# A change to a kernel

A Trainium2 kernel in raw Bass. Each change is traced through the code before it is run; then its result is given, and at the end why.

## The inputs

From the reference program:

~~~python
kernel_name = 'mk_xattn_ffn_d1_seqx_r4_77ce2e'
~~~

The reference program's inputs, by name, type and shape:

~~~text
x: float32 [16, 128, 512]
ctx_1024: float32 [16, 128, 256]
L0_xattn_Wq: float32 [512, 512]
L0_xattn_bq: float32 [512]
L0_xattn_Wk: float32 [256, 512]
L0_xattn_bk: float32 [512]
L0_xattn_Wv: float32 [256, 512]
L0_xattn_bv: float32 [512]
L0_xattn_Wkv_dca: float32 [256, 1024]
L0_xattn_bkv_dca: float32 [1024]
L0_xattn_qn_w: float32 [32]
L0_xattn_qn_b: float32 [32]
L0_xattn_kn_w: float32 [32]
L0_xattn_kn_b: float32 [32]
L0_xattn_kn_dca_w: float32 [32]
L0_xattn_kn_dca_b: float32 [32]
L0_xattn_Wo: float32 [512, 512]
L0_xattn_bo: float32 [512]
L0_ffn_kernel: float32 [512, 512]
L0_ffn_bias: float32 [512]
~~~

## The kernel

This version passes the check below. Parts that the changes do not touch are left out, as marked.

~~~python
from contextlib import ExitStack
import numpy as np
import concourse.bass as bass
from concourse import mybir
FP32 = mybir.dt.float32
FP32R = mybir.dt.float32r
FP16 = mybir.dt.float16
BF16 = mybir.dt.bfloat16
I32 = mybir.dt.int32
ALU = mybir.AluOpType
ACT = mybir.ActivationFunctionType
AX = mybir.AxisListType
class Batch:
    def __init__(self, const, reg=None):
        self.const, self.reg = const, reg
        self.parity = const % 2
    def back(self, n):
        return Batch(self.const - n, self.reg)
    def has(self, n):
        return self.reg is not None or self.const >= n
    def first(self):
        return self.reg is None and self.const == 0
    def index(self):
        return self.const if self.reg is None else self.reg * 2 + self.const
    def scaled(self, n, k):
        if self.reg is None:
            return n * self.const + k
        return self.reg * (2 * n) + (n * self.const + k)
class Signal:
    def __init__(self, sem, per_batch=1, step=1):
        self.sem, self.n, self.step = sem, per_batch, step
    def of(self, batch, k=None):
        k = self.n if k is None else k
        return self.sem, batch.scaled(self.n * self.step, k * self.step)
class ParitySignal:
    def __init__(self, sems, step=16):
        self.sems, self.step = sems, step
    def sem(self, batch):
        return self.sems[batch.parity]
    def of(self, batch):
        return self.sems[batch.parity], self.step * (batch.const // 2 + 1)
def xattn_ffn(nc, x, ctx, Wq, bq, Wk, bk, Wv, bv, Wkv_dca, bkv_dca, qn_w, qn_b, kn_w, kn_b,
              kn_dca_w, kn_dca_b, Wo, bo, ffn_kernel, ffn_bias, out, dca_scratch, stack_scratch):
    B, T, D = x.shape
    CD = ctx.shape[2]
    DCA = 16
    MAIN = ctx.shape[1] - DCA
    H = 16
    HD = D // H
    P = 128
    XC, YC = D // P, CD // P
    G = 4
    HG = H // G
    VW = 2 * HD + 2
    SCALE = float(HD) ** -0.5
    LN_EPS, HEAD_EPS = 1e-5, 1e-6
    QMAX = 127.0
    TINY = 1e-30
    ROUND = 1.5 * 2.0 ** 23
    EXPONENT = 0x7F800000
    with ExitStack() as stack:
        def sb(name, shape, dt=FP32):
            return stack.enter_context(nc.sbuf_tensor(name, shape, dt))
        def signal(name, per_batch=1, step=1):
            return Signal(stack.enter_context(nc.semaphore(name)), per_batch, step)
        def parity_signal(name, step=16):
            return ParitySignal([stack.enter_context(nc.semaphore(f"{name}{p}")) for p in range(2)], step)
        bank = [stack.enter_context(nc.psum_tensor(f"bank{i}", [P, 512], FP32)) for i in range(8)]
        ident = sb("ident", [P, P])
# ... lines 70 to 82 left out
        bias_parts = sb("bias_parts", [3 * H, 3, HD], BF16)
        bias_split = sb("bias_split", [P, 3, D], BF16)
        ones3 = sb("ones3", [P, P], BF16)
        norm_rows = sb("norm_rows", [1, 6, HG, HD])
        affine = sb("affine", [P, 6])
        norm_w = sb("norm_w", [P, 6, HD])
        bound = sb("bound", [P, 2])
# ... lines 90 to 108 left out
        kv_dca = sb("kv_dca", [P, 2, 2, D])
        dca_t, dca_sq = wd_raw[:, 0], wd_raw[:, 1]
        dca_n = dca_sq
        dca_ss, dca_small = sb("dca_ss", [P, 2, H]), sb("dca_small", [P, 6, 2, H])
# ... lines 113 to 120 left out
        q_t, k_t, f_z, f_y = (spent[0][:, i] for i in range(4))
        q_sq, k_sq, q_n, k_n = (spent[1][:, i] for i in range(4))
# ... lines 123 to 130 left out
        q_raw = sb("q_raw", [P, 2, D])
        probs = prob_store[:].rearrange("p a (h n) -> p a h n", n=P)
        k_raw = sb("k_raw", [P, 2, D])
        v_aug = sb("v_aug", [P, 2, H, VW])
        qk_ss, qk_small = sb("qk_ss", [P, 2, H]), sb("qk_small", [P, 6, 2, H])
        q_hi, q_lo = sb("q_hi", [P, XC, P], FP16), sb("q_lo", [P, XC, P], FP16)
        k_hi, k_lo = sb("k_hi", [P, XC, P], FP16), sb("k_lo", [P, XC, P], FP16)
        q_stack = sb("q_stack", [P, 2, HG, XC, P], FP16)
        k_stack = sb("k_stack", [P, 2, HG, XC, P], FP16)
# ... lines 140 to 171 left out
        xres_loaded = parity_signal("xres_loaded")
        x_loaded, y_loaded = parity_signal("x_loaded"), parity_signal("y_loaded")
        vdca_loaded = parity_signal("vdca_loaded")
        kstack_in, qstack_in = parity_signal("kstack_in", 64), parity_signal("qstack_in", 64)
        ln1_steps = signal("ln1_steps", 4)
        ln1_rstd, ln2_rstd = signal("ln1_rstd"), signal("ln2_rstd")
        xn_ready, xplus_ready = signal("xn_ready"), signal("xplus_ready")
# ... lines 179 to 189 left out
        qn_ready, kn_ready = signal("qn_ready"), signal("kn_ready")
        qhi_ready, khi_ready = signal("qhi_ready"), signal("khi_ready")
        qlo_ready, klo_ready = signal("qlo_ready"), signal("klo_ready")
        dcacols_ready = signal("dcacols_ready", 2)
        q_put, k_put = signal("q_put", 2, 16), signal("k_put", 2, 16)
        scores_ready = signal("scores_ready", G)
        max_ready = signal("max_ready", 2 * G)
        maxhi_ready, maxlo_ready = signal("maxhi_ready"), signal("maxlo_ready")
        maxP_ready, maxT_ready = signal("maxP_ready"), signal("maxT_ready")
        shifted_ready = signal("shifted_ready", G)
        probs_ready, pv_ready = signal("probs_ready", G), signal("pv_ready", G)
# ... lines 201 to 212 left out
        def stages(t, reg=None):
            found = []
            for ahead in (3, 2, 1, 0, -1, -2):
                c = t + ahead
                found.append(Batch(c, reg) if reg is not None or 0 <= c < B else None)
            return found
        def run(engine, step, setup=None):
            setup = setup or {}
            for t in range(-3, B + 2):
                if t in setup:
                    setup[t]()
                step(*stages(t))
        @block.sync
        def _(sp):
            def load(into, dst, src):
                sp.dma_start(dst, src).then_inc(into.sem, 16)
            def row(v, n=P):
                return v.rearrange("(a n) -> a n", a=1).to_broadcast([n, v.shape[0]])
            def chunked(w):
                return w.rearrange("(c p) n -> p c n", p=P)
# ... lines 233 to 246 left out
            sp.wait_ge(kvdca_copied.sem, 4)
            sp.dma_start(dca_scratch.rearrange("(j p) n -> p j n", p=P), kv_dca[:, :, 1]).then_inc(dca_stored.sem, 16)
            sp.wait_ge(dca_stored.sem, 16)
            dca_rows = dca_scratch.rearrange("(b r) n -> b r n", r=DCA)
            def spread(N, stack, which, parts, landed):
                for slot, part in enumerate(parts):
                    sp.dma_start(stack[HD * slot:HD * (slot + 1), N.parity].rearrange("p g c n -> p g (c n)"),
                                 stack_scratch[N.parity, which, part].rearrange("(g d) n -> d g n", d=HD)
                                 ).then_inc(landed.sem(N), 16)
            def flat(t):
                return t.rearrange("p c n -> p (c n)")
            def store(E):
                sp.wait_ge(*result_ready.of(E))
                sp.dma_start(out[E.index()], result).then_inc(stored.sem, 16)
            def step(L, A, N, Bt, C, D):
                if L is not None and L.has(2):
                    prev = L.back(2)
                    sp.wait_ge(*xn_ready.of(prev))
                    sp.dma_start(x_in[:, L.parity], x[L.index()]).then_inc(x_loaded.sem(L), 16)
                    sp.wait_ge(*yT_ready.of(prev))
                    sp.dma_start(y_in[:, L.parity], ctx[L.index()]).then_inc(y_loaded.sem(L), 16)
                if N is not None:
                    if N.first():
                        sp.wait_ge(kvdca_ready.sem, 2)
                    if N.has(2):
                        sp.wait_ge(*xplus_ready.of(N.back(2)))
                    sp.dma_start(x_res[N.parity], x[N.index()]).then_inc(xres_loaded.sem(N), 16)
                    put = stack_scratch[N.parity]
                    if N.has(2):
                        sp.wait_ge(*kstack_in.of(N.back(2)))
                        sp.wait_ge(*qstack_in.of(N.back(2)))
                    sp.wait_ge(*khi_ready.of(N))
                    sp.wait_ge(*dcacols_ready.of(N))
                    sp.dma_start(put[0, 0], flat(k_hi[:])).then_inc(k_put.sem, 16)
                    sp.wait_ge(*klo_ready.of(N))
                    sp.dma_start(put[0, 1], flat(k_lo[:])).then_inc(k_put.sem, 16)
                    sp.wait_ge(*qhi_ready.of(N))
                    sp.dma_start(put[1, 0], flat(q_hi[:])).then_inc(q_put.sem, 16)
                    sp.wait_ge(*qlo_ready.of(N))
                    sp.dma_start(put[1, 1], flat(q_lo[:])).then_inc(q_put.sem, 16)
                    if N.has(2):
                        sp.wait_ge(*shifted_ready.of(N.back(2)))
                    sp.wait_ge(*k_put.of(N))
                    spread(N, k_stack, 0, (0, 1, 0, 1), kstack_in)
                    sp.wait_ge(*q_put.of(N))
                    spread(N, q_stack, 1, (0, 0, 1, 1), qstack_in)
                if D is not None and D.has(1):
                    store(D.back(1))
                if A is not None:
                    if A.has(2):
                        sp.wait_ge(*pv_ready.of(A.back(2)))
                    sp.dma_start(v_aug[MAIN:P, A.parity, :, HD:2 * HD],
                                 dca_rows[A.index()].rearrange("p (h d) -> p h d", d=HD)
                                 ).then_inc(vdca_loaded.sem(A), 16)
# ... lines 301 to 305 left out
        def _(pool):
# ... lines 307 to 321 left out
            pool.wait_ge(pool_steps.sem, 6)
            g.memset(v_aug[0:MAIN, :, :, 2 * HD + 1:VW], 0.0).then_inc(tiles_made.sem, 1)
            g.memset(v_aug[0:MAIN, :, :, 2 * HD:2 * HD + 1], 1.0).then_inc(tiles_made.sem, 1)
            g.memset(minus_round[:], -ROUND).then_inc(tiles_made.sem, 1)
            g.memset(max_parts[:], 0.0).then_inc(tiles_made.sem, 1)
# ... lines 327 to 338 left out
            def blocks(t):
                return t.rearrange("p (c n) -> p c n", n=P)
            def setup_rows():
                pool.wait_ge(norms_in.sem, 16 * 6)
                g.tensor_copy(norm_rows[:], norm_w[0:1].unsqueeze(2).to_broadcast([1, 6, HG, HD])
                              ).then_inc(rows_made.sem, 1)
            def step(L, A, N, Bt, C, D):
                def centred():
                    if C is not None:
                        if C.first():
                            pool.wait_ge(ffn_quantised.sem, 2)
                            pool.wait_ge(wlo_ready.sem, 6)
                            pool.wait_ge(outb_ready.sem, 1)
                        pool.wait_ge(*ln2_steps.of(C, 4))
                        g.tensor_tensor(f_small[:, 6:7], f_small[:, 1:2], minus_half[:], ALU.pow
                                        ).then_inc(ln2_rstd.sem, 1)
                        if C.has(1):
                            pool.wait_ge(*frnd_ready.of(C.back(1)))
                        g.tensor_scalar(f_cent, x1[:, C.const % 4], f_small[:, 0:1], 1.0, ALU.add, ALU.mult
                                        ).then_inc(fcent_ready.sem, 1)
                def low(lo, n, hi, n_ready, hi_ready, put, done, keys):
                    pool.wait_ge(*n_ready.of(N))
                    pool.wait_ge(*hi_ready.of(N))
                    if N.has(1):
                        pool.wait_ge(*put.of(N.back(1)))
                    g.tensor_tensor(lo[:, :, 0:keys], blocks(n)[:, :, 0:keys], hi[:, :, 0:keys], ALU.subtract
                                    ).then_inc(done.sem, 1)
                def dca_columns():
                    if N.has(1):
                        pool.wait_ge(*k_put.of(N.back(1)))
                    cols = slice(DCA * N.index(), DCA * (N.index() + 1))
                    g.tensor_copy(k_hi[:, :, MAIN:P], kdca_hi[:, :, cols]).then_inc(dcacols_ready.sem, 1)
                    g.tensor_copy(k_lo[:, :, MAIN:P], kdca_lo[:, :, cols]).then_inc(dcacols_ready.sem, 1)
                def combine(gr):
                    pool.wait_ge(*seg_ready.of(Bt, gr + 1))
                    if Bt.has(1):
                        pool.wait_ge(*cT_ready.of(Bt.back(1)))
                    g.tensor_tensor(ctx_out[:, HG * gr:HG * (gr + 1)], seg_out[:, gr % 2, :, 0], seg_out[:, gr % 2, :, 1],
                                    ALU.add).then_inc(ctx_ready.sem, 1)
# ... lines 378 to 382 left out
                if N is not None:
                    if N.has(1):
                        dca_columns()
                    low(k_lo, k_n, k_hi, kn_ready, khi_ready, k_put, klo_ready, MAIN)
                    low(q_lo, q_n, q_hi, qn_ready, qhi_ready, q_put, qlo_ready, P)
                    if N.first():
                        for j in range(2):
                            pool.wait_ge(dcan_ready.sem, j + 1)
# ... lines 391 to 396 left out
                if Bt is not None:
# ... lines 398 to 400 left out
                    if Bt.has(1):
                        pool.wait_ge(*x1_ready.of(Bt.back(1)))
                    g.tensor_tensor(x_plus, x_res[Bt.parity], out_bias[:], ALU.add).then_inc(xplus_ready.sem, 1)
                centred()
                if D is not None:
# ... lines 406 to 437 left out
        def _(act):
            s = nc.scalar
            def copy(dst, src):
                return s.activation(dst, src, ACT.Copy)
            def load(into, dst, src):
                act.dma_start(dst, src).then_inc(into.sem, 16)
            def k_half(b):
                return b.rearrange("(h s d) -> h s d", s=2, d=HD)[:, 0]
# ... lines 446 to 476 left out
            def setup_heads():
                act.wait_ge(wo_in.sem, 16)
                copy(wo_hi[:], wo_raw[:]).then_inc(whi_ready.sem, 1)
                act.wait_ge(dcass_ready.sem, 1)
                s.activation(dca_small[:, 1], dca_small[:, 0], ACT.Ln).then_inc(dcaln_ready.sem, 1)
                act.wait_ge(dcaln_ready.sem, 1)
                s.activation(dca_small[:, 2], dca_small[:, 1], ACT.Exp, scale=-0.5).then_inc(dcaexp_ready.sem, 1)
            def setup_dca():
                for j in range(2):
                    act.wait_ge(dcaT_ready.sem, j + 1)
                    src = bank[4 + j][:, :]
                    s.activation(dca_n[:, j], src, ACT.Identity, bias=affine[:, 5:6], scale=affine[:, 4:5]
                                 ).then_inc(dcan_ready.sem, 1)
                    s.activation(kdca_hi[:, :, P * j:P * (j + 1)], src.rearrange("p (c n) -> p c n", n=P), ACT.Identity,
                                 bias=affine[:, 5:6], scale=affine[:, 4:5]).then_inc(dcahi_ready.sem, 1)
            def setup_ffn():
                act.wait_ge(fwide_ready.sem, 1)
                copy(fk_scale[:], bank[6][:, :]).then_inc(fkscale_ready.sem, 1)
                copy(fk_inv[:], bank[7][:, :]).then_inc(fkscale_ready.sem, 1)
            def step(L, A, N, Bt, C, D):
                def rsqrt(ln_at, exp_at, src, sig_in, ln_sig, exp_sig, batch, k):
                    act.wait_ge(*sig_in.of(batch, k))
                    s.activation(ln_at, src, ACT.Ln).then_inc(ln_sig.sem, 1)
                    act.wait_ge(*ln_sig.of(batch))
                    s.activation(exp_at, ln_at, ACT.Exp, scale=-0.5).then_inc(exp_sig.sem, 1)
                def flat(t):
                    return t.rearrange("p c n -> p (c n)")
                def expo(gr):
                    if Bt.first() and gr == 0:
                        act.wait_ge(pow2_ready.sem, 1)
                    act.wait_ge(*shifted_ready.of(Bt, gr + 1))
                    if gr >= 2:
                        act.wait_ge(*pv_ready.of(Bt, gr - 1))
                    elif Bt.has(1):
                        act.wait_ge(*pv_ready.of(Bt.back(1), gr + 3))
                    s.activation(flat(probs[:, gr % 2]), bank[4 + gr % 2][:, :], ACT.Exp,
                                 scale=exp_scale[:, 0:1]).then_inc(probs_ready.sem, 1)
                def normed(T_ready, bk, keys, first_col, n, n_ready, lo_done):
                    if N.first():
                        act.wait_ge(affine_ready.sem, 2)
                    act.wait_ge(*T_ready.of(N))
                    if N.has(1):
                        act.wait_ge(*lo_done.of(N.back(1)))
                    src = bank[bk][:, :].rearrange("p (c n) -> p c n", n=P)[:, :, 0:keys]
                    gain, shift = affine[:, first_col:first_col + 1], affine[:, first_col + 1:first_col + 2]
                    s.activation(n.rearrange("p (c n) -> p c n", n=P)[:, :, 0:keys], src, ACT.Identity, bias=shift,
                                 scale=gain).then_inc(n_ready.sem, 1)
                def high(hi, n, n_ready, keys, put, done):
                    act.wait_ge(*n_ready.of(N))
                    if N.has(1):
                        act.wait_ge(*put.of(N.back(1)))
                    copy(hi[:, :, 0:keys], n.rearrange("p (c n) -> p c n", n=P)[:, :, 0:keys]).then_inc(done.sem, 1)
                if N is not None:
# ... lines 530 to 533 left out
                    copy(v_aug[0:MAIN, N.parity, :, 0:HD],
                         bank[3][0:MAIN, :].rearrange("p (h d) -> p h d", d=HD)).then_inc(vaug_ready.sem, 1)
                if A is not None:
                    act.wait_ge(*yT_ready.of(A))
                    if A.has(1):
                        act.wait_ge(*v_ready.of(A.back(1)))
                    copy(flat(yT_hi[:]), bank[1][:, 0:CD]).then_inc(yhi_ready.sem, 1)
                    act.wait_ge(*xT_ready.of(A))
                    if A.has(1):
                        act.wait_ge(*q_ready.of(A.back(1)))
                    copy(flat(xT_hi[:]), bank[0][:, :]).then_inc(xhi_ready.sem, 1)
                if N is not None:
                    normed(kT_ready, 6, MAIN, 2, k_n, kn_ready, klo_ready)
# ... lines 547 to 551 left out
                        act.wait_ge(*shifted_ready.of(Bt.back(1)))
                    copy(maxT[:], bank[1][:, :].bitcast(BF16)[:, 0:P]).then_inc(maxT_ready.sem, 1)
                if N is not None:
                    high(q_hi, q_n, qn_ready, P, q_put, qhi_ready)
                    if N.first():
                        setup_dca()
                if A is not None:
                    act.wait_ge(*k_ready.of(A))
                    if A.has(2):
                        act.wait_ge(*kt_ready.of(A.back(2)))
                    copy(k_raw[0:MAIN, A.parity], bank[3][0:MAIN, :]).then_inc(kraw_ready.sem, 1)
                if Bt is not None:
                    expo(0)
                    expo(1)
                if A is not None:
                    act.wait_ge(*q_ready.of(A))
                    if A.has(2):
                        act.wait_ge(*qt_ready.of(A.back(2)))
                    copy(q_raw[:, A.parity], bank[2][:, :]).then_inc(qraw_ready.sem, 1)
                if A is not None:
                    act.wait_ge(*kraw_ready.of(A))
                    if A.first():
                        act.wait_ge(wlo_ready.sem, 4)
                    if A.has(1):
                        act.wait_ge(*kss_ready.of(A.back(1)))
                    s.activation(k_sq[0:MAIN], k_raw[0:MAIN, A.parity], ACT.Square).then_inc(ksq_ready.sem, 1)
                if Bt is not None:
                    expo(2)
# ... lines 580 to 586 left out
                if C is not None:
                    act.wait_ge(*fT_ready.of(C))
                    if C.has(1):
                        act.wait_ge(*ffn_ready.of(C.back(1)))
                    copy(flat(f_intT[:]), bank[1][:, :].bitcast(BF16)[:, 0:P * XC]).then_inc(fintT_ready.sem, 1)
                if A is not None:
                    act.wait_ge(*qraw_ready.of(A))
                    if A.has(1):
                        act.wait_ge(*qss_ready.of(A.back(1)))
                    s.activation(q_sq, q_raw[:, A.parity], ACT.Square).then_inc(qsq_ready.sem, 1)
                if D is not None:
                    act.wait_ge(*yrnd_ready.of(D))
# ... lines 599 to 607 left out
                if Bt is not None:
                    act.wait_ge(*cT_ready.of(Bt))
                    if Bt.has(1):
                        act.wait_ge(*attn_ready.of(Bt.back(1)))
                    copy(flat(cT_hi[:]), bank[6][:, :]).then_inc(chi_ready.sem, 1)
            run(act, step, {-2: setup_projections, -1: setup_heads, 0: setup_ffn})
        @block.vector
        def _(dve):
            v = nc.vector
            count = [0]
            def link(ins):
                count[0] += 1
                ins.then_inc(dve_steps.sem, 1)
                dve.wait_ge(dve_steps.sem, count[0])
            def grouped(ap):
                return ap.rearrange("p (h d) -> p h d", d=HD)
            def wide(ap):
                return ap.unsqueeze(2).to_broadcast([ap.shape[0], ap.shape[1], HD])
            def centre(heads, chunks, means, done):
                link(v.tensor_reduce(means, heads, AX.X, ALU.add))
                link(v.tensor_scalar(means, means, 1.0 / HD, None, ALU.mult))
                v.tensor_tensor(heads, heads, means.unsqueeze(3).to_broadcast([P, chunks, heads.shape[2], HD]),
                                ALU.subtract).then_inc(done.sem, 1)
            def k_heads(n):
                return wkv_raw[:, n].rearrange("p c (h s d) -> p c h s d", s=2, d=HD)[:, :, :, 0]
            def low_kv(n):
                for half, lo, hi in ((0, wk_lo, wk_hi), (1, wv_lo, wv_hi)):
                    dve.wait_ge(whi_ready.sem, 2 * n + half + 1)
                    v.tensor_tensor(lo[:].rearrange("p c (n h d) -> p n c h d", n=2, d=HD)[:, n],
                                    wkv_raw[:, n].rearrange("p c (h s d) -> p c h s d", s=2, d=HD)[:, :, :, half],
                                    hi[:].bitcast(FP32).rearrange("p c (n h d) -> p n c h d", n=2, d=HD)[:, n],
                                    ALU.subtract).then_inc(wlo_ready.sem, 1)
            def low_weights(k, lo, hi, src):
                dve.wait_ge(whi_ready.sem, k)
                v.tensor_tensor(lo[:], src, hi[:].bitcast(FP32), ALU.subtract).then_inc(wlo_ready.sem, 1)
            def setup_biases():
                dve.wait_ge(biases_in.sem, 64)
                link(v.tensor_reduce(bias_mean[:], bias_heads[:], AX.X, ALU.add))
                link(v.tensor_scalar(bias_mean[:], bias_mean[:], 1.0 / HD, None, ALU.mult))
                link(v.tensor_scalar(bias_heads[:], bias_heads[:], bias_mean[:, 0:1], None, ALU.subtract))
                for part in range(3):
                    cast = v.tensor_copy(bias_parts[:, part], bias_heads[:])
                    if part < 2:
                        link(cast)
                        link(v.tensor_tensor(bias_heads[:], bias_heads[:], bias_parts[:, part], ALU.subtract))
                    else:
                        cast.then_inc(bias_parted.sem, 1)
# ... lines 655 to 680 left out
            def setup_squares():
                dve.wait_ge(gcols_ready.sem, 1)
                v.tensor_scalar(affine[:, 0:2], bank[6][:, 0:2], pow2_inv[:, 0:1], None, ALU.mult
                                ).then_inc(affine_ready.sem, 1)
                v.tensor_scalar(affine[:, 2:6], bank[6][:, 2:6], pow2_inv[:, 1:2], None, ALU.mult
                                ).then_inc(affine_ready.sem, 1)
                dve.wait_ge(dcasq_ready.sem, 1)
                link(v.tensor_reduce(dca_ss[:], dca_sq.rearrange("p j (h d) -> p j h d", d=HD), AX.X, ALU.add))
                v.tensor_scalar(dca_small[:, 0], dca_ss[:], 1.0 / HD, HEAD_EPS, ALU.mult, ALU.add
                                ).then_inc(dcass_ready.sem, 1)
            def setup_dca():
                dve.wait_ge(dcaexp_ready.sem, 1)
                link(newton(1, dca_small[:, 0], dca_small[:, 2], dca_small[:, 3]))
                link(newton(2, dca_small[:, 3], dca_small[:, 2], dca_small[:, 4]))
                link(newton(3, dca_small[:, 4], dca_small[:, 2], dca_small[:, 5]))
                for j in range(2):
                    v.tensor_tensor(grouped(dca_t[:, j]), grouped(kv_dca[:, j, 0]), wide(dca_small[:, 5, j]), ALU.mult
                                    ).then_inc(dcat_ready.sem, 1)
            def setup_columns():
                dve.wait_ge(fk_in.sem, 16)
                v.tensor_reduce(fk_abs, fk_raw[:].rearrange("p c n -> p n c"), AX.X, ALU.max, apply_absolute_value=True
                                ).then_inc(fkabs_ready.sem, 1)
            def setup_maxima():
                dve.wait_ge(fkT_ready.sem, 1)
                link(v.tensor_reduce(fk_cols[:, 0], bank[7][:, :].rearrange("p (c n) -> p c n", n=P), AX.X, ALU.max))
                link(v.tensor_scalar(fk_cols[:, 0], fk_cols[:, 0], TINY, 1.0 / QMAX, ALU.max, ALU.mult))
                v.reciprocal(fk_cols[:, 1], fk_cols[:, 0]).then_inc(fcols_ready.sem, 1)
            def setup_values():
                dve.wait_ge(bvT_ready.sem, 1)
                link(v.tensor_copy(bv_cols[:], bank[7][:, 8:8 + 2 * XC]))
                v.tensor_tensor(bv_sum[:], bv_cols[:, 0:XC], bv_cols[:, XC:2 * XC], ALU.add
                                ).then_inc(bv_sum_ready.sem, 1)
            def setup_output():
                dve.wait_ge(outb_ready.sem, 1)
                dve.wait_ge(bo_in.sem, 16)
                v.tensor_tensor(out_bias[:], bank[7][:, :], bo_row[:], ALU.add).then_inc(out_bias_ready.sem, 1)
# ... lines 717 to 729 left out
            def chain(batch, steps, k, ins):
                ins.then_inc(steps.sem, 1)
                dve.wait_ge(*steps.of(batch, k))
            def newton(k, a, guess, out_at):
                if k == 1:
                    return v.scalar_tensor_tensor(out_at, guess, -0.5, a, ALU.mult, ALU.mult)
                if k == 2:
                    return v.tensor_tensor(out_at, a, guess, ALU.mult)
                return v.scalar_tensor_tensor(out_at, a, 1.5, guess, ALU.add, ALU.mult)
            def row_scale(b):
                return f_small[:, 12 + 2 * b.parity:13 + 2 * b.parity]
            def finish(E):
                dve.wait_ge(*u_ready.of(E))
                if E.has(1):
                    dve.wait_ge(*stored.of(E.back(1)))
                v.scalar_tensor_tensor(result, f_u, row_scale(E), x1[:, E.const % 4], ALU.mult, ALU.add
                                       ).then_inc(result_ready.sem, 1)
            def step(L, A, N, Bt, C, D):
                def maxima(gr):
                    b = N if gr < 2 else Bt
                    dve.wait_ge(*scores_ready.of(b, gr + 1))
                    if b.has(1):
                        dve.wait_ge(*maxlo_ready.of(b.back(1)))
                    s4 = bank[4 + gr % 2][:, :].rearrange("p (h n) -> p h n", n=P)
                    for seg, lo, hi in ((0, 0, MAIN), (1, MAIN, P)):
                        v.tensor_reduce(neg_max[:, HG * gr:HG * (gr + 1), seg], s4[:, :, lo:hi], AX.X, ALU.max,
                                        negate=True).then_inc(max_ready.sem, 1)
                def normalise(gr):
                    dve.wait_ge(*pv_ready.of(Bt, gr + 1))
                    pv = bank[6 + gr % 2][:, 0:HG * VW].rearrange("p (h n) -> p h n", n=VW)
                    v.reciprocal(rden[:, gr % 2], pv[:, :, 2 * HD:VW]).then_inc(rden_ready.sem, 1)
                    dve.wait_ge(*rden_ready.of(Bt, gr + 1))
                    if gr >= 2:
                        dve.wait_ge(*ctx_ready.of(Bt, gr - 1))
                    elif Bt.has(1):
                        dve.wait_ge(*ctx_ready.of(Bt.back(1), gr + 3))
                    v.tensor_tensor(seg_out[:, gr % 2], pv[:, :, 0:2 * HD].rearrange("p h (s d) -> p h s d", d=HD),
                                    rden[:, gr % 2].unsqueeze(3).to_broadcast([P, HG, 2, HD]), ALU.mult
                                    ).then_inc(seg_ready.sem, 1)
                def flat(t):
                    return t.rearrange("p c n -> p (c n)")
                def low_part(lo, hi, src, hi_ready, lo_used, batch, done):
                    dve.wait_ge(*hi_ready.of(batch))
                    if batch.has(1):
                        dve.wait_ge(*lo_used.of(batch.back(1)))
                    v.tensor_tensor(flat(lo[:]), src, flat(hi[:]).bitcast(FP32), ALU.subtract).then_inc(done.sem, 1)
                def sum_squares(n, rows, sq, sq_ready, done):
                    dve.wait_ge(*sq_ready.of(A))
                    if A.first():
                        dve.wait_ge(tiles_made.sem, 8)
                    if A.has(1):
                        dve.wait_ge(*head_steps.of(A.back(1), 1))
                    v.tensor_reduce(qk_ss[0:rows, n], grouped(sq[0:rows]), AX.X, ALU.add).then_inc(done.sem, 1)
                if N is not None:
                    dve.wait_ge(*qss_ready.of(N))
# ... lines 785 to 789 left out
                                                            ALU.mult, ALU.add))
                if C is not None:
                    low_part(cT_lo, cT_hi, bank[6][:, :], chi_ready, attn_ready, C, clo_ready)
                if N is not None:
                    dve.wait_ge(*head_exp.of(N))
                    newton(1, qk_small[:, 0], qk_small[:, 2], qk_small[:, 3]).then_inc(head_steps.sem, 1)
                    dve.wait_ge(*head_steps.of(N, 2))
                    newton(2, qk_small[:, 3], qk_small[:, 2], qk_small[:, 4]).then_inc(head_steps.sem, 1)
                    dve.wait_ge(*head_steps.of(N, 3))
                    newton(3, qk_small[:, 4], qk_small[:, 2], qk_small[:, 5]).then_inc(head_steps.sem, 1)
                    dve.wait_ge(*head_steps.of(N, 4))
                    if N.has(1):
                        dve.wait_ge(*kT_ready.of(N.back(1)))
                    v.tensor_tensor(grouped(k_t[0:MAIN]), grouped(k_raw[0:MAIN, N.parity]),
                                    wide(qk_small[0:MAIN, 5, 1]), ALU.mult).then_inc(kt_ready.sem, 1)
                    if N.has(1):
                        dve.wait_ge(*qT_ready.of(N.back(1)))
                    v.tensor_tensor(grouped(q_t), grouped(q_raw[:, N.parity]), wide(qk_small[:, 5, 0]), ALU.mult
                                    ).then_inc(qt_ready.sem, 1)
                    if N.first():
                        setup_dca()
# ... lines 811 to 817 left out
                if Bt is not None:
                    dve.wait_ge(*max_ready.of(Bt))
                    if Bt.has(1):
                        dve.wait_ge(*maxP_ready.of(Bt.back(1)))
                    v.tensor_copy(max_parts[:, 0:2 * H], flat(neg_max[:])).then_inc(maxhi_ready.sem, 1)
                    dve.wait_ge(*maxhi_ready.of(Bt))
                    v.tensor_tensor(max_parts[:, 2 * H:4 * H], flat(neg_max[:]), max_parts[:, 0:2 * H], ALU.subtract
                                    ).then_inc(maxlo_ready.sem, 1)
                    if Bt.first():
                        setup_output()
# ... lines 828 to 859 left out
                if L is not None:
                    dve.wait_ge(*x_loaded.of(L))
                    if L.has(1):
                        dve.wait_ge(*xn_ready.of(L.back(1)))
                    v.bn_stats(x_stat[:], x_in[:, L.parity]).then_inc(ln1_steps.sem, 1)
                if D is not None:
                    dve.wait_ge(*yscale_steps.of(D, 2))
# ... lines 867 to 896 left out
                        low_weights(6, wo_lo, wo_hi, wo_raw[:])
                if A is not None:
                    sum_squares(0, P, q_sq, qsq_ready, qss_ready)
                if N is not None:
                    maxima(0)
                    maxima(1)
            run(dve, step, {-2: setup_projections, -1: setup_squares, 0: setup_maxima})
            finish(Batch(B - 1))
        @block.tensor
        def _(pe):
            mm, tr = nc.tensor.matmul, nc.tensor.transpose
            def split_product(dst, xT_h, xT_l, w_h, w_l, chunks, bias, m):
                first = chunks[0] == 0
                if bias is not None and first:
                    mm(dst, ones3[:, 0:m], bias, start=True, stop=False)
                    first = False
                for c in chunks:
                    for a, w in ((xT_h, w_h), (xT_h, w_l), (xT_l, w_h)):
                        last = mm(dst, a[:, c, 0:m], w[:, c, :], start=first,
                                  stop=c == xT_h.shape[1] - 1 and a is xT_l)
                        first = False
                return last
# ... lines 919 to 937 left out
            def setup_columns():
                pe.wait_ge(rows_made.sem, 1)
                pe.wait_ge(kvdca_copied.sem, 4)
                for n in range(6):
                    last = mm(bank[6][:, n:n + 1], norm_rows[0:1, n].rearrange("a g d -> a (g d)"), ident[0:1, 0:1],
                              start=True, stop=True)
                last.then_inc(gcols_ready.sem, 1)
                pe.wait_ge(bv_in.sem, 16 * 3)
                tr(bank[7][:, 8:16], bv_rows[:], ident[0:8, 0:8]).then_inc(bvT_ready.sem, 1)
            def setup_dca():
                for j in range(2):
                    pe.wait_ge(dcat_ready.sem, j + 1)
                    for c in range(XC):
                        last = tr(bank[4 + j][:, P * c:P * (c + 1)], dca_t[:, j, P * c:P * (c + 1)], ident[:])
                    last.then_inc(dcaT_ready.sem, 1)
# ... lines 953 to 969 left out
                last.then_inc(outb_ready.sem, 1)
            def step(L, A, N, Bt, C, D):
                def scores(gr):
                    b = N if gr < 2 else Bt
                    if gr >= 2:
                        pe.wait_ge(*max_ready.of(b, 2 * (gr - 1)))
                    elif b.has(1):
                        pe.wait_ge(*probs_ready.of(b.back(1), gr + 3))
                    for h in range(HG):
                        last = mm(bank[4 + gr % 2][:, P * h:P * (h + 1)], q_stack[:, b.parity, h, gr],
                                  k_stack[:, b.parity, h, gr], start=True, stop=True)
                    last.then_inc(scores_ready.sem, 1)
                def shifted(gr):
                    if gr >= 2:
                        pe.wait_ge(*probs_ready.of(Bt, gr - 1))
                    for h in range(HG):
                        hh = HG * gr + h
                        at = bank[4 + gr % 2][:, P * h:P * (h + 1)]
                        mm(at, k_stack[:, Bt.parity, h, gr], q_stack[:, Bt.parity, h, gr], start=True, stop=False)
                        last = mm(at, sel[:, hh], maxT[:], start=False, stop=True)
                    last.then_inc(shifted_ready.sem, 1)
                def weigh(gr):
                    pe.wait_ge(*probs_ready.of(Bt, gr + 1))
                    if gr == 0:
                        pe.wait_ge(*vdca_loaded.of(Bt))
# ... lines 995 to 1008 left out
                if Bt is not None:
                    if Bt.first():
                        pe.wait_ge(sel_made.sem, 4)
                if A is not None:
                    p = A.parity
                    pe.wait_ge(*y_loaded.of(A))
                    for c in range(YC):
# ... lines 1016 to 1047 left out
                if Bt is not None:
                    pe.wait_ge(*maxhi_ready.of(Bt))
                    pe.wait_ge(*maxlo_ready.of(Bt))
                    if A is not None:
                        pe.wait_ge(*yhi_ready.of(A))
# ... lines 1053 to 1063 left out
                if A is not None:
# ... lines 1065 to 1068 left out
                    if N is not None:
                        pe.wait_ge(*qn_ready.of(N))
                    split_product(bank[2][:, :], xT_hi, xT_lo, wq_hi, wq_lo, range(XC // 2), bias_split[:, 0], P)
                if Bt is not None:
                    pe.wait_ge(*maxT_ready.of(Bt))
                    pe.wait_ge(*max_ready.of(Bt))
                    shifted(0)
                    shifted(1)
# ... lines 1077 to 1099 left out
                    for c in range(XC):
                        last = mm(bank[0][:, :], f_intT[:, c, :], fk_int[:, c, :], start=c == 0, stop=c == XC - 1)
                    last.then_inc(ffn_ready.sem, 1)
                if N is not None:
                    pe.wait_ge(*kstack_in.of(N))
                    pe.wait_ge(*qstack_in.of(N))
                    scores(0)
                    scores(1)
                if Bt is not None:
                    pe.wait_ge(*ctx_ready.of(Bt))
                    pe.wait_ge(*seg_ready.of(Bt))
# ... lines 1111 to 1119 left out
_INS = ["x", "ctx_1024", "L0_xattn_Wq", "L0_xattn_bq", "L0_xattn_Wk", "L0_xattn_bk", "L0_xattn_Wv", "L0_xattn_bv",
        "L0_xattn_Wkv_dca", "L0_xattn_bkv_dca", "L0_xattn_qn_w", "L0_xattn_qn_b", "L0_xattn_kn_w", "L0_xattn_kn_b",
        "L0_xattn_kn_dca_w", "L0_xattn_kn_dca_b", "L0_xattn_Wo", "L0_xattn_bo", "L0_ffn_kernel", "L0_ffn_bias"]
def kernel(**inputs):
# ... lines 1124 to 1127 left out
    for name in _INS:
        a = np.ascontiguousarray(inputs[name])
        arrays[f"in_{name}"] = a
        args.append(nc.dram_tensor(f"in_{name}", a.shape, mybir.dt.from_np(a.dtype), kind="ExternalInput").ap())
    shape = tuple(arrays["in_x"].shape)
    out = nc.dram_tensor("out_0", shape, FP32, kind="ExternalOutput").ap()
    scratch = nc.dram_tensor("dca_scratch", (256, shape[2]), FP32, kind="Internal").ap()
    stacks = nc.dram_tensor("stack_scratch", (2, 2, 2, 128, 512), FP16, kind="Internal").ap()
# ... lines 1136 to 1139 left out
~~~

## The check

Each version is built for the chip and then run in the instruction-level simulator with its race detector on. The run must end, and the outputs must be finite and agree with the reference within bounds. A version can fail by a data race, a semaphore race, a deadlock, NaN or inf, wrong values, a read of memory that it has not written, or a refusal by the build. The simulator fills memory that was never written with NaN and refuses most reads of bytes that still belong to an earlier tile. The race detector takes semaphore waits and drains, with what follows from them, as order. Queue order serves between TensorE's matmuls and transposes, except in the row-tile case below; on another engine it does not order a compute instruction's write after an earlier compute instruction's read, whatever the distance. It also counts as data races, when nothing orders them, two engines on one PSUM bank and 32-partition quadrant, reads included; two matmuls from different row tiles of one tiling mode into one bank and quadrant; and two Pool instructions in which different Q7 cores both read or both write the same 16 partitions, the cores being counted from each operand's start partition. A wait on an engine's compute instruction covers its earlier compute instructions. Most reads of SBUF or PSUM bytes last written under another tensor's name are refused, padding included.

## Change 1, to the kernel above

~~~diff
--- before.py
+++ after.py
@@ -83,7 +83,7 @@
         bias_parts = sb("bias_parts", [3 * H, 3, HD], BF16)
         bias_split = sb("bias_split", [P, 3, D], BF16)
         ones3 = sb("ones3", [P, P], BF16)
-        norm_rows = sb("norm_rows", [1, 6, HG, HD])
+        norm_rows = sb("norm_rows", [1, 6, HD, HG])
         affine = sb("affine", [P, 6])
         norm_w = sb("norm_w", [P, 6, HD])
         bound = sb("bound", [P, 2])
@@ -172,7 +172,7 @@
         xres_loaded = parity_signal("xres_loaded")
         x_loaded, y_loaded = parity_signal("x_loaded"), parity_signal("y_loaded")
         vdca_loaded = parity_signal("vdca_loaded")
-        kstack_in, qstack_in = parity_signal("kstack_in", 64), parity_signal("qstack_in", 64)
+        kstack_in, qstack_in = parity_signal("kstack_in"), parity_signal("qstack_in", 32)
         ln1_steps = signal("ln1_steps", 4)
         ln1_rstd, ln2_rstd = signal("ln1_rstd"), signal("ln2_rstd")
         xn_ready, xplus_ready = signal("xn_ready"), signal("xplus_ready")
@@ -191,7 +191,7 @@
         qhi_ready, khi_ready = signal("qhi_ready"), signal("khi_ready")
         qlo_ready, klo_ready = signal("qlo_ready"), signal("klo_ready")
         dcacols_ready = signal("dcacols_ready", 2)
-        q_put, k_put = signal("q_put", 2, 16), signal("k_put", 2, 16)
+        qhi_put, qlo_put, k_put = signal("qhi_put", 1, 16), signal("qlo_put", 1, 16), signal("k_put", 2, 16)
         scores_ready = signal("scores_ready", G)
         max_ready = signal("max_ready", 2 * G)
         maxhi_ready, maxlo_ready = signal("maxhi_ready"), signal("maxlo_ready")
@@ -248,11 +248,10 @@
             sp.dma_start(dca_scratch.rearrange("(j p) n -> p j n", p=P), kv_dca[:, :, 1]).then_inc(dca_stored.sem, 16)
             sp.wait_ge(dca_stored.sem, 16)
             dca_rows = dca_scratch.rearrange("(b r) n -> b r n", r=DCA)
-            def spread(N, stack, which, parts, landed):
-                for slot, part in enumerate(parts):
-                    sp.dma_start(stack[HD * slot:HD * (slot + 1), N.parity].rearrange("p g c n -> p g (c n)"),
-                                 stack_scratch[N.parity, which, part].rearrange("(g d) n -> d g n", d=HD)
-                                 ).then_inc(landed.sem(N), 16)
+            def twice(parts):
+                return parts.unsqueeze(0).to_broadcast([2, parts.shape[0], HG * D])
+            def rows(t):
+                return t.rearrange("p g c n -> p (g c n)")
             def flat(t):
                 return t.rearrange("p c n -> p (c n)")
             def store(E):
@@ -272,6 +271,7 @@
                         sp.wait_ge(*xplus_ready.of(N.back(2)))
                     sp.dma_start(x_res[N.parity], x[N.index()]).then_inc(xres_loaded.sem(N), 16)
                     put = stack_scratch[N.parity]
+                    pair = put.rearrange("w s (d g) n -> w (s d) (g n)", g=HG)
                     if N.has(2):
                         sp.wait_ge(*kstack_in.of(N.back(2)))
                         sp.wait_ge(*qstack_in.of(N.back(2)))
@@ -281,15 +281,17 @@
                     sp.wait_ge(*klo_ready.of(N))
                     sp.dma_start(put[0, 1], flat(k_lo[:])).then_inc(k_put.sem, 16)
                     sp.wait_ge(*qhi_ready.of(N))
-                    sp.dma_start(put[1, 0], flat(q_hi[:])).then_inc(q_put.sem, 16)
+                    sp.dma_start(put[1, 0], flat(q_hi[:])).then_inc(qhi_put.sem, 16)
                     sp.wait_ge(*qlo_ready.of(N))
-                    sp.dma_start(put[1, 1], flat(q_lo[:])).then_inc(q_put.sem, 16)
+                    sp.dma_start(put[1, 1], flat(q_lo[:])).then_inc(qlo_put.sem, 16)
                     if N.has(2):
                         sp.wait_ge(*shifted_ready.of(N.back(2)))
                     sp.wait_ge(*k_put.of(N))
-                    spread(N, k_stack, 0, (0, 1, 0, 1), kstack_in)
-                    sp.wait_ge(*q_put.of(N))
-                    spread(N, q_stack, 1, (0, 0, 1, 1), qstack_in)
+                    sp.dma_start(rows(k_stack[:, N.parity]), twice(pair[0])).then_inc(kstack_in.sem(N), 16)
+                    for part in range(2):
+                        sp.wait_ge(*(qhi_put, qlo_put)[part].of(N))
+                        sp.dma_start(rows(q_stack[2 * HD * part:2 * HD * (part + 1), N.parity]),
+                                     twice(pair[1, HD * part:HD * (part + 1)])).then_inc(qstack_in.sem(N), 16)
                 if D is not None and D.has(1):
                     store(D.back(1))
                 if A is not None:
@@ -340,7 +342,7 @@
                 return t.rearrange("p (c n) -> p c n", n=P)
             def setup_rows():
                 pool.wait_ge(norms_in.sem, 16 * 6)
-                g.tensor_copy(norm_rows[:], norm_w[0:1].unsqueeze(2).to_broadcast([1, 6, HG, HD])
+                g.tensor_copy(norm_rows[:], norm_w[0:1].unsqueeze(3).to_broadcast([1, 6, HD, HG])
                               ).then_inc(rows_made.sem, 1)
             def step(L, A, N, Bt, C, D):
                 def centred():
@@ -384,7 +386,7 @@
                     if N.has(1):
                         dca_columns()
                     low(k_lo, k_n, k_hi, kn_ready, khi_ready, k_put, klo_ready, MAIN)
-                    low(q_lo, q_n, q_hi, qn_ready, qhi_ready, q_put, qlo_ready, P)
+                    low(q_lo, q_n, q_hi, qn_ready, qhi_ready, qlo_put, qlo_ready, P)
                     if N.first():
                         for j in range(2):
                             pool.wait_ge(dcan_ready.sem, j + 1)
@@ -552,7 +554,7 @@
                         act.wait_ge(*shifted_ready.of(Bt.back(1)))
                     copy(maxT[:], bank[1][:, :].bitcast(BF16)[:, 0:P]).then_inc(maxT_ready.sem, 1)
                 if N is not None:
-                    high(q_hi, q_n, qn_ready, P, q_put, qhi_ready)
+                    high(q_hi, q_n, qn_ready, P, qhi_put, qhi_ready)
                     if N.first():
                         setup_dca()
                 if A is not None:
@@ -621,8 +623,12 @@
                 dve.wait_ge(dve_steps.sem, count[0])
             def grouped(ap):
                 return ap.rearrange("p (h d) -> p h d", d=HD)
+            def by_head(ap):
+                return ap.rearrange("p (c g d) -> p c g d", g=HG, d=HD)
+            def head_inner(ap):
+                return ap.rearrange("p (c d g) -> p c g d", g=HG, d=HD)
             def wide(ap):
-                return ap.unsqueeze(2).to_broadcast([ap.shape[0], ap.shape[1], HD])
+                return ap.rearrange("p (c g) -> p c g", g=HG).unsqueeze(3).to_broadcast([ap.shape[0], XC, HG, HD])
             def centre(heads, chunks, means, done):
                 link(v.tensor_reduce(means, heads, AX.X, ALU.add))
                 link(v.tensor_scalar(means, means, 1.0 / HD, None, ALU.mult))
@@ -694,7 +700,7 @@
                 link(newton(2, dca_small[:, 3], dca_small[:, 2], dca_small[:, 4]))
                 link(newton(3, dca_small[:, 4], dca_small[:, 2], dca_small[:, 5]))
                 for j in range(2):
-                    v.tensor_tensor(grouped(dca_t[:, j]), grouped(kv_dca[:, j, 0]), wide(dca_small[:, 5, j]), ALU.mult
+                    v.tensor_tensor(head_inner(dca_t[:, j]), by_head(kv_dca[:, j, 0]), wide(dca_small[:, 5, j]), ALU.mult
                                     ).then_inc(dcat_ready.sem, 1)
             def setup_columns():
                 dve.wait_ge(fk_in.sem, 16)
@@ -746,10 +752,9 @@
                                        ).then_inc(result_ready.sem, 1)
             def step(L, A, N, Bt, C, D):
                 def maxima(gr):
-                    b = N if gr < 2 else Bt
-                    dve.wait_ge(*scores_ready.of(b, gr + 1))
-                    if b.has(1):
-                        dve.wait_ge(*maxlo_ready.of(b.back(1)))
+                    dve.wait_ge(*scores_ready.of(Bt, gr + 1))
+                    if Bt.has(1):
+                        dve.wait_ge(*maxlo_ready.of(Bt.back(1)))
                     s4 = bank[4 + gr % 2][:, :].rearrange("p (h n) -> p h n", n=P)
                     for seg, lo, hi in ((0, 0, MAIN), (1, MAIN, P)):
                         v.tensor_reduce(neg_max[:, HG * gr:HG * (gr + 1), seg], s4[:, :, lo:hi], AX.X, ALU.max,
@@ -790,6 +795,9 @@
                                                             ALU.mult, ALU.add))
                 if C is not None:
                     low_part(cT_lo, cT_hi, bank[6][:, :], chi_ready, attn_ready, C, clo_ready)
+                if Bt is not None:
+                    maxima(0)
+                    maxima(1)
                 if N is not None:
                     dve.wait_ge(*head_exp.of(N))
                     newton(1, qk_small[:, 0], qk_small[:, 2], qk_small[:, 3]).then_inc(head_steps.sem, 1)
@@ -800,11 +808,11 @@
                     dve.wait_ge(*head_steps.of(N, 4))
                     if N.has(1):
                         dve.wait_ge(*kT_ready.of(N.back(1)))
-                    v.tensor_tensor(grouped(k_t[0:MAIN]), grouped(k_raw[0:MAIN, N.parity]),
+                    v.tensor_tensor(head_inner(k_t[0:MAIN]), by_head(k_raw[0:MAIN, N.parity]),
                                     wide(qk_small[0:MAIN, 5, 1]), ALU.mult).then_inc(kt_ready.sem, 1)
                     if N.has(1):
                         dve.wait_ge(*qT_ready.of(N.back(1)))
-                    v.tensor_tensor(grouped(q_t), grouped(q_raw[:, N.parity]), wide(qk_small[:, 5, 0]), ALU.mult
+                    v.tensor_tensor(head_inner(q_t), by_head(q_raw[:, N.parity]), wide(qk_small[:, 5, 0]), ALU.mult
                                     ).then_inc(qt_ready.sem, 1)
                     if N.first():
                         setup_dca()
@@ -897,9 +905,6 @@
                         low_weights(6, wo_lo, wo_hi, wo_raw[:])
                 if A is not None:
                     sum_squares(0, P, q_sq, qsq_ready, qss_ready)
-                if N is not None:
-                    maxima(0)
-                    maxima(1)
             run(dve, step, {-2: setup_projections, -1: setup_squares, 0: setup_maxima})
             finish(Batch(B - 1))
         @block.tensor
@@ -939,7 +944,7 @@
                 pe.wait_ge(rows_made.sem, 1)
                 pe.wait_ge(kvdca_copied.sem, 4)
                 for n in range(6):
-                    last = mm(bank[6][:, n:n + 1], norm_rows[0:1, n].rearrange("a g d -> a (g d)"), ident[0:1, 0:1],
+                    last = mm(bank[6][:, n:n + 1], norm_rows[0:1, n].rearrange("a d g -> a (d g)"), ident[0:1, 0:1],
                               start=True, stop=True)
                 last.then_inc(gcols_ready.sem, 1)
                 pe.wait_ge(bv_in.sem, 16 * 3)
@@ -970,14 +975,13 @@
                 last.then_inc(outb_ready.sem, 1)
             def step(L, A, N, Bt, C, D):
                 def scores(gr):
-                    b = N if gr < 2 else Bt
                     if gr >= 2:
-                        pe.wait_ge(*max_ready.of(b, 2 * (gr - 1)))
-                    elif b.has(1):
-                        pe.wait_ge(*probs_ready.of(b.back(1), gr + 3))
+                        pe.wait_ge(*max_ready.of(Bt, 2 * (gr - 1)))
+                    elif Bt.has(1):
+                        pe.wait_ge(*probs_ready.of(Bt.back(1), gr + 3))
                     for h in range(HG):
-                        last = mm(bank[4 + gr % 2][:, P * h:P * (h + 1)], q_stack[:, b.parity, h, gr],
-                                  k_stack[:, b.parity, h, gr], start=True, stop=True)
+                        last = mm(bank[4 + gr % 2][:, P * h:P * (h + 1)], q_stack[:, Bt.parity, h, gr],
+                                  k_stack[:, Bt.parity, h, gr], start=True, stop=True)
                     last.then_inc(scores_ready.sem, 1)
                 def shifted(gr):
                     if gr >= 2:
@@ -1009,6 +1013,10 @@
                 if Bt is not None:
                     if Bt.first():
                         pe.wait_ge(sel_made.sem, 4)
+                    pe.wait_ge(*kstack_in.of(Bt))
+                    pe.wait_ge(*qstack_in.of(Bt))
+                    scores(0)
+                    scores(1)
                 if A is not None:
                     p = A.parity
                     pe.wait_ge(*y_loaded.of(A))
@@ -1100,11 +1108,6 @@
                     for c in range(XC):
                         last = mm(bank[0][:, :], f_intT[:, c, :], fk_int[:, c, :], start=c == 0, stop=c == XC - 1)
                     last.then_inc(ffn_ready.sem, 1)
-                if N is not None:
-                    pe.wait_ge(*kstack_in.of(N))
-                    pe.wait_ge(*qstack_in.of(N))
-                    scores(0)
-                    scores(1)
                 if Bt is not None:
                     pe.wait_ge(*ctx_ready.of(Bt))
                     pe.wait_ge(*seg_ready.of(Bt))
~~~

### Trace

1. The hunks in order.
- `norm_rows` goes from `[1, 6, HG, HD]` to `[1, 6, HD, HG]`, same bytes.
- `kstack_in` steps 16 and `qstack_in` steps 32 instead of 64.
- `q_put` splits into `qhi_put` and `qlo_put`.
- SP: `spread` goes; `twice`, `rows` and `pair` come in; eight spreading DMAs become three.
- Pool: `setup_rows` broadcasts on the last axis; `low` for q waits `qlo_put`.
- ACT: `high` for q waits `qhi_put`.
- DVE: `by_head` and `head_inner` are added, `wide` becomes four-dimensional; `dca_t`, `k_t` and `q_t` are written in a new column order; `maxima(0)` and `maxima(1)` move from the end of the step (stage N) to after `low_part` (stage Bt).
- PE: the gain matmul reads `(d g)`; `scores(0)` and `scores(1)` move from late in the step (stage N) to its head (stage Bt).

2. Sizes. `stack_scratch` is `(2, 2, 2, 128, 512)`, and k_hi of width XC·P fills rows of 512, so D = 512, XC = 4, HD = 32, HG = 4, VW = 66. `stages` gives N = t+1, Bt = t, C = t−1.

3. Does the new layout reach the stacks correctly? `head_inner` writes head 4c+g, element d, to column 128c + 4d + g. After transposing chunk c the partition is 4d+g. Row 4d+g of `put[w, s]` therefore holds (d, g), and the row carries (c, token). In `pair`, s has stride 65536 and d has stride 2048, so 32·2048 = 65536 lets `(s d)` merge; g has stride 512, so `(g n)` is 2048 contiguous elements. `pair[0]` is [64, 2048], and `twice` gives hi, lo, hi, lo over 128 partitions, the old `(0, 1, 0, 1)`. For q, `pair[1, 0:32]` twice fills partitions 0–63 and `pair[1, 32:64]` twice fills 64–127, the old `(0, 0, 1, 1)`. Within a partition, g then c then n matches `k_stack[p, parity, g, c, n]`. Contents equal the old ones.

4. Are the new DMA operands legal? The destination is [128, 2048] and the source [2, 64, 2048] with a zero step first. Both hold 262144 elements; q has [64, 2048] against [2, 32, 2048]. The destination partition is dim 0 alone and names each byte once. On DMA the Trainium skill allows a source to repeat, and treats a leading broadcast of two copies as a limit on engines used, not an error. Descriptor counts are tiny. Whether the builder insists on equal ranks is not visible; this stays a residual risk, not a finding.

5. Stack semaphores. k has one DMA: batch 0 waits 16 and batch 2 waits 32 on the same parity semaphore. q has two DMAs: 32, then 64. SP waits `kstack_in.of(N.back(2))` and `qstack_in.of(N.back(2))` before that slot's next round, so no partial count from another batch can satisfy a wait. `qhi_put.of(N)` is 16(N+1), and SP waits it before the next batch's put. Counts agree.

6. DRAM and stack reuse. `sp.wait_ge(*k_put.of(N))` asks 32(N+1), covering both k halves. Each q half waits its own put before being read. Overwriting slot N waits `shifted_ready.of(N.back(2))`, and that batch's scores come earlier on PE. Closed.

7. Does splitting `q_put` expose q_hi? Pool's `low` for N−1 reads q_hi, while of the puts ACT's `high` for N now waits only `qhi_put(N−1)`, which for N−1 ≥ 1 does not cover that Pool read. `high` also waits `qn_ready(N)`, behind `normed`, whose line is `act.wait_ge(*lo_done.of(N.back(1)))`. The k call passes `klo_ready`; the q call is among left-out lines, but it overwrites q_n, which the same Pool instruction reads, so it needs that completion too. With it ACT is after Pool's read. q_lo is protected by `qlo_put.of(N.back(1))`.

8. DVE operand shapes. `wide(qk_small[0:112, 5, 1])` goes [112, 16] → [112, 4, 4] → [112, 4, 4, 32]. `by_head(k_raw)` is [112, 4, 4, 32], and `head_inner(k_t)` is the same shape with steps 128, 1, 4. That is three free dimensions per operand, and the Trainium skill's DVE page gives `s3s3d3_tt` three 3-D patterns. All are fp32 in SBUF starting at partition 0. The step-4 write only costs speed.

9. Do the gains follow the layout? `norm_w[0:1].unsqueeze(3)` becomes [1, 6, 32, 4], all of it written by the Pool copy. The matmul reads 128 values in d-then-g order, so `affine[4d+g]` is weight d. The DCA keys use `head_inner(dca_t)` too, so all three paths agree.

10. Trips of the moved scores. At t = −1, N = 0 and no scores run; at t = 0, Bt = 0 runs scores(0) and (1). In a middle trip t = 2, batch 2 waits `probs_ready.of(batch 1, 3)` = 7 and then 8, meaning expo(2) and expo(3) have finished reading banks 4 and 5. At t = B−1 the last batch runs, though N is None. Each batch gets the two groups once, in order.

11. Can the move deadlock? PE at the head of t waits for stacks produced by SP, Pool, ACT and DVE work of t−1. DVE before `maxima(0)` at t waits `qss_ready(N)` from t−1 and `chi_ready(C)`, behind PE's tail of t−1. Neither needs PE work after the new scores. Group 2 waits `max_ready.of(Bt, 2)`, supplied by maxima(0), which needs only group 0. At t = 0 `setup_maxima` now precedes maxima(0) and waits `fkT_ready`; PE's line for that is left out. No printed line closes a cycle.

12. What order did the old tail waits carry? On PE, between old and new places lie the tail and the setup of t = 0. The tail waits `ctx_ready` and `seg_ready`, covering DVE's reads of the PV banks. Earlier in t = −1, `pe.wait_ge(*qn_ready.of(N))` covers ACT's kT and qT bank reads before a later setup could reuse them.

13. On DVE, `newton(3)` writes `qk_small[:, 5]`, which the previous batch's q_t instruction read; queue order is not enough for that. The old `scores_ready` wait gave it. The new `maxima(0)` precedes the newtons and waits `scores_ready(Bt)`, which follows qstack_in, q_hi, qT and `qt_ready(Bt)`. Order survives. `qk_small[:, 0]` is rewritten earlier, but `head_steps.of(N, 2)` and `head_exp.of(N)` ended its readers. `neg_max` keeps its `maxlo_ready` wait.

14. Weighing. Layout, counts, lifetimes and waits are consistent. The riskiest new access is ACT's q_hi write under `qhi_put`, closed by `act.wait_ge(*lo_done.of(N.back(1)))`; the unequal DMA ranks are the remaining doubt. The forecast is a pass.

Verdict before the run: it passes the check (chance of passing: 79 in 100).

### Result

The version passed the check. It also gave the right result on a Trainium2 chip.

## Why change 1 passed

A near version failed with a semaphore race:

~~~text
SemaphoreRace: SP (I-91) waits for semaphore $198 q_put >= 16, which can be met by SP (I-85) (incremented it to 16) and also by SP (I-87) (incremented it to 32): on hardware the wait may pass after either.
~~~

From that version to this one:

~~~diff
--- before.py
+++ after.py
@@ -192,5 +192,5 @@
         qlo_ready, klo_ready = signal("qlo_ready"), signal("klo_ready")
         dcacols_ready = signal("dcacols_ready", 2)
-        q_put, k_put = signal("q_put", 2, 16), signal("k_put", 2, 16)
+        qhi_put, qlo_put, k_put = signal("qhi_put", 1, 16), signal("qlo_put", 1, 16), signal("k_put", 2, 16)
         scores_ready = signal("scores_ready", G)
         max_ready = signal("max_ready", 2 * G)
@@ -282,7 +282,7 @@
                     sp.dma_start(put[0, 1], flat(k_lo[:])).then_inc(k_put.sem, 16)
                     sp.wait_ge(*qhi_ready.of(N))
-                    sp.dma_start(put[1, 0], flat(q_hi[:])).then_inc(q_put.sem, 16)
+                    sp.dma_start(put[1, 0], flat(q_hi[:])).then_inc(qhi_put.sem, 16)
                     sp.wait_ge(*qlo_ready.of(N))
-                    sp.dma_start(put[1, 1], flat(q_lo[:])).then_inc(q_put.sem, 16)
+                    sp.dma_start(put[1, 1], flat(q_lo[:])).then_inc(qlo_put.sem, 16)
                     if N.has(2):
                         sp.wait_ge(*shifted_ready.of(N.back(2)))
@@ -290,5 +290,5 @@
                     sp.dma_start(rows(k_stack[:, N.parity]), twice(pair[0])).then_inc(kstack_in.sem(N), 16)
                     for part in range(2):
-                        sp.wait_ge(*q_put.of(N, part + 1))
+                        sp.wait_ge(*(qhi_put, qlo_put)[part].of(N))
                         sp.dma_start(rows(q_stack[2 * HD * part:2 * HD * (part + 1), N.parity]),
                                      twice(pair[1, HD * part:HD * (part + 1)])).then_inc(qstack_in.sem(N), 16)
@@ -387,5 +387,5 @@
                         dca_columns()
                     low(k_lo, k_n, k_hi, kn_ready, khi_ready, k_put, klo_ready, MAIN)
-                    low(q_lo, q_n, q_hi, qn_ready, qhi_ready, q_put, qlo_ready, P)
+                    low(q_lo, q_n, q_hi, qn_ready, qhi_ready, qlo_put, qlo_ready, P)
                     if N.first():
                         for j in range(2):
@@ -555,5 +555,5 @@
                     copy(maxT[:], bank[1][:, :].bitcast(BF16)[:, 0:P]).then_inc(maxT_ready.sem, 1)
                 if N is not None:
-                    high(q_hi, q_n, qn_ready, P, q_put, qhi_ready)
+                    high(q_hi, q_n, qn_ready, P, qhi_put, qhi_ready)
                     if N.first():
                         setup_dca()
~~~

The easiest place to break was the q half of the stack load. The change reads each half of `pair[1, ...]` as soon as its own put has landed, so SP needs to tell the hi put from the lo put.

The near version kept one semaphore and waited `q_put.of(N, part + 1)`. For batch 0, part 0 that is `q_put >= 16`. Both puts are already issued by then and each adds 16. The message says so: the wait by I-91 "can be met by SP (I-85) (incremented it to 16) and also by SP (I-87) (incremented it to 32)". The rule comes from the message, and the Trainium skill's DMA page gives the hardware reason: increments of two DMAs in flight on one semaphore mix, so 16 does not show that the first has landed. The load could then read `put[1, 0]` before it is written.

Here `sp.wait_ge(*(qhi_put, qlo_put)[part].of(N))` waits on a semaphore that only one put per batch raises. The next batch's put on it is issued after this wait. In the kernel before the change, one `q_put` was safe because `sp.wait_ge(*q_put.of(N))` asked for the full 32 of both puts before any q read.

`kstack_in` and `qstack_in` were resized to one and two DMAs, 16 and 32, which matches.

The trace in hindsight. The forecast was right. Step 5 decided it: `qhi_put.of(N)` is 16(N+1), raised by one put per batch and waited by SP before the next. Step 6 adds that "each q half waits its own put before being read". The trace did not name the shared-count hazard that the split avoids. Step 7 rests on the left-out q call of `normed`, step 11 on PE's left-out `fkT_ready` line, and step 12 on left-out PE lines. The result settles step 4's doubt: the build took the unequal ranks of `twice(pair[0])` and the [128, 2048] destination, and the chip run gave right values.

To carry over. When a wait for all of several DMAs on one semaphore is cut into waits for each, check whether the others can already be in flight at the first wait; if so, and nothing orders their increments after the ones that the wait counts, each needs its own semaphore.
